# A change to a kernel

A Trainium2 kernel in raw Bass. Each change is traced through the code before it is run; then its result is given, and at the end why.

## The inputs

From the reference program:

~~~python
kernel_name = 'mk_conv_attn_hybrid_d2_conv_nhwc512_r4_e9dcb6'
~~~

The reference program's inputs, by name, type and shape:

~~~text
x: float32 [8, 48, 48, 128]
L0_conv_W_in: float32 [128, 512]
L0_conv_conv_k: float32 [3, 3, 1, 256]
L0_conv_W_xproj: float32 [256, 40]
L0_conv_W_dt: float32 [8, 256]
L0_conv_b_dt: float32 [256]
L0_conv_A_log: float32 [16]
L0_conv_Dskip: float32 [256]
L0_conv_W_dtN: float32 [256, 16]
L0_conv_b_dtN: float32 [16]
L0_conv_ln_g: float32 [256]
L0_conv_ln_b: float32 [256]
L0_conv_W_out: float32 [256, 128]
L0_conv_b_out: float32 [128]
L1_attn_norm_gamma: float32 [128]
L1_attn_w_qkv: float32 [384, 128]
L1_attn_w_out: float32 [128, 128]
L1_attn_out_gamma: float32 [128]
L1_ffn_Wg: float32 [128, 8]
L1_ffn_W1: float32 [8, 128, 384]
L1_ffn_W2: float32 [8, 384, 128]
L1_ffn_W3: float32 [8, 128, 384]
L1_ffn_b3: float32 [8, 384]
~~~

## The kernel

This version passes the check below. Parts that the changes do not touch are left out, as marked.

~~~python
from contextlib import ExitStack
import numpy as np
import concourse.bass as bass
from concourse import mybir
ALU = mybir.AluOpType
ACT = mybir.ActivationFunctionType
AX = mybir.AxisListType
# ... lines 8 to 13 stand in the diff
DI, NS, RK = 256, 16, 8
HV = DI // P
T = 384
ROWS = T // W
NC = L // T
TT = T // P
NT = L // P
JB = P // NS
NB = DI // JB
QD = 4
NH, DH = 8, 16
# ... lines 25 to 37 stand in the diff
    idx = np.arange(P)
    group = (idx[:, None] // 4 == idx[None, :] // 4).astype(np.float32) / 4
    heads = (idx[:, None] // DH == idx[None, :] // DH).astype(np.float32)
    mean = np.full((P, P), 1.0 / DI, np.float32)
# ... lines 42 to 50 stand in the diff
    with ExitStack() as ctx:
        def sb(name, shape, dt=F32):
            return ctx.enter_context(nc.sbuf_tensor(name, shape, dt))
# ... lines 54 to 60 stand in the diff
        w_z = sb("w_z", [P, DI])
        w_xp = sb("w_xp", [P, HV, RK + 2 * NS])
# ... lines 63 to 65 left out
        w_out = sb("w_out", [P, HV, D])
        b_out, ones = sb("b_out", [1, D]), sb("ones", [1, P])
        vecs = sb("vecs", [P, 16])
        w_qkv = sb("w_qkv", [P, 3 * D])
# ... lines 70 to 77 stand in the diff
        gx = sb("gx", [P, H + 2, W + 2])
        t1 = sb("t1", [P, NT, D])
        big_t = sb("big_t", [P, L])
        big_k = sb("big_k", [P, L])
        big_u = sb("big_u", [P, NT, D])
        qv = sb("qv", [P, 2, NT, D])
# ... lines 84 to 107 left out
        st = sb("st", [P, NT, 6])
        mv = sb("mv", [P, NT, 2])
        r1, r2, nb = (sb(n, [P, NT]) for n in ("r1", "r2", "nb"))
# ... lines 111 to 117 stand in the diff
        ps_dt, ps_x, ps_y, ps_conv = (psum(n) for n in ("ps_dt", "ps_x", "ps_y", "ps_conv"))
        ps_main, ps_h, ps_g, ps_sum = (psum(n) for n in ("ps_main", "ps_h", "ps_g", "ps_sum"))
        class Next:
            def __init__(self, j):
                self.j = j
        class Sem:
            def __init__(self, name, per, unit=1, first=0):
                self.sem = ctx.enter_context(nc.semaphore(name))
                self.per, self.unit, self.first = per, unit, first
            def at(self, i, k):
                if isinstance(i, Next):
                    return i.j * (self.per * self.unit) + (self.first + (self.per + k) * self.unit)
                return i * (self.per * self.unit) + (self.first + k * self.unit)
        banks = [ps_main, ps_h, ps_g, ps_sum]
        MAIN, HB, GB, SB = range(4)
# ... lines 133 to 135 left out
            scan_uses += [f"{name}{c + dc}" for name, n, dc in BESIDE if 0 <= c + dc < NC]
# ... lines 137 to 149 stand in the diff
            aux_of[name] = (b, aux_per[b])
            aux_per[b] += 1
        bank_names = ("main", "h", "g", "sum")
        aux_full = [Sem(f"{bank_names[b]}_full", aux_per[b]) for b in range(4)]
        aux_free = [Sem(f"{bank_names[b]}_free", aux_per[b], first=1) for b in range(4)]
        def aux(name):
            return banks[aux_of[name][0]]
        def free(i, name):
            b, k = aux_of[name]
            return aux_free[b].sem, aux_free[b].at(i, k)
        def full(i, name):
            b, k = aux_of[name]
            return aux_full[b].sem, aux_full[b].at(i, k + 1)
        def read(i, name):
            b, k = aux_of[name]
            return aux_free[b].sem, aux_free[b].at(i, k + 1)
        def fills(name):
            return aux_full[aux_of[name][0]].sem
        def frees(name):
            return aux_free[aux_of[name][0]].sem
# ... lines 170 to 176 left out
        SC = NB * NC
        s_const = Sem("s_const", 0)
        s_half = Sem("s_half", 0)
        s_clear, s_setup, s_rate = Sem("s_clear", 0), Sem("s_setup", 0), Sem("s_rate", 0)
# ... lines 181 to 189 left out
        s_dtread = Sem("s_dtread", SC, first=1)
        s_xrep = Sem("s_xrep", SC)
        s_xread = Sem("s_xread", SC, first=1)
# ... lines 193 to 202 left out
        s_xc = Sem("s_xc", 2 * NC, first=1)
        s_gn = Sem("s_gn", 2)
# ... lines 205 to 212 stand in the diff
        s_qexp = Sem("s_qexp", 1)
        s_q = Sem("s_q", 1)
        s_top, s_topexp = Sem("s_top", 1), Sem("s_topexp", 1)
        act_step, act_post = Sem("act_step", ACT_STEPS[0]), Sem("act_post", ACT_STEPS[1])
# ... lines 217 to 244 stand in the diff
                (state[:, 0:6, :].rearrange("p s t -> p (s t)"), a["conv_k"].broadcast_to([P, 9 * DI])),
                (w_xp[:, :, :], a["w_xp"].rearrange("(h p) n -> p h n", p=P)),
                (w_dtn[:, :, :], a["w_dtn"].rearrange("(h p) n -> p h n", p=P)),
                (w_dt[:, :], a["w_dt"]),
# ... lines 249 to 255 stand in the diff
            n_const = 16 * len(loads)
            def stack(i, c, k):
                s_full, dst_of = ((s_xstack, x_stack), (s_dtstack, dt_stack))[k]
                sp.wait_ge(s_lo.sem, s_lo.at(i, 2 * c + k + 1))
                for part in range(PARTS):
# ... lines 261 to 285 stand in the diff
            image(None, B - 1)
        @block.gpsimd
        def _(pool):
# ... lines 289 to 296 stand in the diff
                        k = NB * c + n
                        pool.wait_ge(s_state.sem, s_state.at(i, k + 1))
# ... lines 299 to 307 stand in the diff
            pe.wait_ge(s_clear.sem, N_CLEAR)
            pe.wait_ge(s_setup.sem, N_SETUP)
            def transposes(i, names, src):
                for g, name in enumerate(names):
                    pe.wait_ge(*free(i, name))
                    for k in range(TT):
                        ins = pe.transpose(aux(name)[:, P * k:P * k + P], src(TT * g + k), eye[:, :])
                    ins.then_inc(fills(name), 1)
# ... lines 316 to 318 left out
            def group_norm(i):
                for k, name in enumerate(("gm", "gv")):
                    pe.wait_ge(*free(i, name))
                    pe.wait_ge(s_gn.sem, s_gn.at(i, k + 1))
                    pe.matmul(aux(name)[:, 0:1], group[:, :], gmv[:, 2 * k:2 * k + 1], start=True, stop=True).then_inc(fills(name), 1)
            def halves(i, name, lhs, rhs, rows=P, inputs=()):
                pe.wait_ge(*free(i, name))
                for x in other_bank(name, *inputs):
                    pe.wait_ge(*read(i, x))
                for hf in range(HV):
                    ins = pe.matmul(aux(name)[0:rows, 0:T], lhs[:, hf, :], rhs[:, hf, :], start=hf == 0, stop=hf == HV - 1)
                ins.then_inc(fills(name), 1)
            def conv(i, c, hf, tap):
                if tap == 0:
                    pe.wait_ge(s_xc.sem, s_xc.at(i, 2 * c + hf))
# ... lines 334 to 398 left out
            def finish(i, c, name):
# ... lines 400 to 407 left out
                if name != "out":
                    src = y if name == "mean" else y_sq
# ... lines 410 to 443 left out
            def attend_context(i):
# ... lines 445 to 451 left out
                ins.then_inc(fills("ctx"), 1)
                pe.wait_ge(*free(i, "ctx2"))
                for x in other_bank("ctx2", "ctx"):
                    pe.wait_ge(*read(i, x))
                pe.matmul(aux("ctx2")[:, 0:D], ctx_t[:, :], w_proj[:, :], start=True, stop=True).then_inc(fills("ctx2"), 1)
            def attend_out(i):
                pe.wait_ge(s_q.sem, s_q.at(i, 1))
                transposes(i, [f"qT{g}" for g in range(NC)], lambda k: qv[:, 0, k, :])
                for g in range(NC):
                    name = f"ao{g}"
                    pe.wait_ge(*free(i, name))
                    for x in other_bank(name, "ctx2", f"qT{g}"):
                        pe.wait_ge(*read(i, x))
# ... lines 465 to 467 left out
                    ins.then_inc(fills(name), 1)
            def route(i):
                for g in range(NC):
                    name = f"uT{g}"
                    pe.wait_ge(s_xn.sem, s_xn.at(i, 2 * NC + g + 1))
                    pe.wait_ge(*free(i, name))
                    for k in range(TT):
                        ins = pe.transpose(aux(name)[:, P * k:P * k + P], big_u[:, TT * g + k, :], eye[:, :])
                    ins.then_inc(fills(name), 1)
                pe.wait_ge(*free(i, "logit"))
                for x in other_bank("logit", *(f"uT{g}" for g in range(NC))):
                    pe.wait_ge(*read(i, x))
# ... lines 480 to 503 stand in the diff
                    for tap in range(9):
                        conv(i, c, hf, tap)
            def first(i, lo, hi):
# ... lines 507 to 526 left out
            with pe.Fori(0, B - 1) as j:
# ... lines 528 to 533 left out
                first(i, 0, 6)
                attend_out(j)
                convs(i, 1)
# ... lines 537 to 560 stand in the diff
            act.wait_ge(s_rate.sem, 2)
# ... lines 562 to 566 left out
            def tie(j, ins):
                count[1] += 1
                ins.then_inc(act_post.sem, 1)
                act.wait_ge(act_post.sem, act_post.at(j, count[1]))
# ... lines 571 to 574 left out
            def evacuate(i, name, dst, src, func=ACT.Copy, **kw):
                act.wait_ge(*full(i, name))
                act.activation(dst, src, func, **kw).then_inc(frees(name), 1)
            roots = [0]
            def root(j, buf):
# ... lines 580 to 582 left out
                act.activation(buf, buf, ACT.Exp, scale=-0.5).then_inc(s_root.sem, 1)
            def load(i):
                logs()
                act.wait_ge(aux_free[MAIN].sem, aux_free[MAIN].at(i, 0))
                image = i.j + 1 if isinstance(i, Next) else i
                rows = a["x"][bass.ds(image, 1)].rearrange("o (k p) d -> p (o k) d", p=P)
# ... lines 589 to 595 stand in the diff
                    evacuate(i, f"xT{g}", gx[:, 1 + ROWS * g:1 + ROWS * g + ROWS, 1:1 + W],
                             aux(f"xT{g}")[:, 0:T].rearrange("p (r w) -> p r w", w=W))
            def group_norm(i):
                group_var = gmv[:, 5:6]
                act.wait_ge(*read(i, "gv"))
                link(i, act.activation(group_var, group_var, ACT.Ln))
                act.activation(group_var, group_var, ACT.Exp, scale=-0.5).then_inc(s_groot.sem, 1)
            def copy_conv(i, c, hf):
# ... lines 604 to 606 left out
                act.activation(xc[:, c % 3, hf, :], ps_conv[:, 0:T], ACT.Copy).then_inc(s_xc.sem, 1)
            def copy_C(i, c):
                if c >= 2:
                    act.wait_ge(s_prod.sem, s_prod.at(i, NB * (c - 1)))
                evacuate(i, f"C{c}", c_rep[:, c % 2, :], aux(f"C{c}")[:, 0:T])
            def copy_B(i, c):
                if c >= 1:
                    act.wait_ge(*read(i, f"dtN{c - 1}"))
# ... lines 615 to 621 left out
            def softplus(i, c, k):
                if k == 0:
                    act.wait_ge(*read(i, f"dt1{c}"))
# ... lines 625 to 634 left out
            def first_part(i, c, k):
# ... lines 636 to 642 left out
                src = dt if k else xc[:, c % 3]
# ... lines 644 to 684 left out
            def finish(i, c, n):
# ... lines 686 to 688 left out
                    inverse_root(i, c, n - 11)
# ... lines 690 to 701 stand in the diff
                    act.wait_ge(s_dtrep.sem, s_dtrep.at(i, k + 1))
                    if k >= 2:
                        act.wait_ge(s_state.sem, s_state.at(i, k - 1))
                    act.activation(decay[:, n % 2, :], ps_dt[:, 0:T], ACT.Exp, scale=decay_rate).then_inc(s_dtread.sem, 1)
# ... lines 706 to 719 left out
            def normalise(i, k, src, dst):
                act.wait_ge(s_coef.sem, s_coef.at(i, k + 1))
                for g in range(NC):
                    for t in range(TT * g, TT * g + TT):
                        ins = act.activation(dst[:, t, :], src[:, t, :], ACT.Identity, bias=nb[:, t:t + 1], scale=r1[:, t:t + 1])
                    ins.then_inc(s_xn.sem, 1)
# ... lines 726 to 729 left out
            def attend_project(i):
# ... lines 731 to 734 left out
                act.wait_ge(s_out.sem, s_out.at(i, 0))
# ... lines 736 to 738 left out
            def attend_context(i):
                for g in (NC - 3, NC - 2, NC - 1):
                    act.wait_ge(*read(i, f"kT{g}"))
                act.wait_ge(s_kmax.sem, s_kmax.at(i, 1))
                act.activation(big_k[:, :], big_k[:, :], ACT.Exp, bias=k_col[:, 0:1], accum_out=k_col[:, 1:2]).then_inc(s_kexp.sem, 1)
                act.wait_ge(s_qsub.sem, s_qsub.at(i, 1))
                act.activation(qv[:, 0], qv[:, 0], ACT.Exp).then_inc(s_qexp.sem, 1)
# ... lines 746 to 752 left out
            def attend_norm(i):
                root(i, r1[:, :])
                ao = big_k[:, :].rearrange("p (k d) -> p k d", d=D)
                normalise(i, 1, ao, ao)
            def route(i):
                root(i, r1[:, :])
                normalise(i, 2, acc, big_u)
                for g in range(NC):
# ... lines 761 to 766 stand in the diff
            def first(i, lo, hi):
# ... lines 768 to 786 left out
            with act.Fori(0, B - 1) as j:
# ... lines 788 to 796 left out
                first(i, 0, 6)
# ... lines 798 to 800 left out
                first(i, 6, 13)
# ... lines 802 to 810 stand in the diff
            count[:], roots[0] = (0, 0), 0
# ... lines 812 to 814 left out
            attend_context(j)
# ... lines 816 to 823 stand in the diff
        @block.vector
        def _(dve):
            dve.wait_ge(s_const.sem, n_const)
            for k, (dst, src) in enumerate(((w_b, w_xp[:, :, RK:RK + NS]), (w_c, w_xp[:, :, RK + NS:RK + 2 * NS]), (w_n, w_dtn[:, :, :]))):
                for hf in range(HV):
                    dve.tensor_copy(dst[:, hf, :].rearrange("p (n j) -> p n j", j=JB),
                                    src[:, hf, :].unsqueeze(2).broadcast_to([P, NS, JB])).then_inc(s_setup.sem, 1)
            taps = state[:, 0:6, :].rearrange("p s t -> p (s t)").rearrange("p (k d) -> p k d", d=DI)
            for tap in range(9):
                dve.tensor_tensor(w_conv[:, tap, :], y[:, 0, 0:DI], taps[:, tap, :], ALU.mult).then_inc(s_setup.sem, 1)
            dve.tensor_scalar(w_qkv[:, :], w_qkv[:, :], norm_gamma, None, ALU.mult).then_inc(s_setup.sem, 1)
            dve.tensor_copy(copy[:, :, :].rearrange("p (s b) m -> p s (b m)", s=2), prod[0:32 * PARTS, 0:2, 0:256]).then_inc(s_setup.sem, 1)
            dve.wait_ge(s_clear.sem, N_CLEAR)
            dve.wait_ge(s_setup.sem, N_SETUP)
            dve.tensor_scalar(vecs[:, 4:8], vecs[:, 4:8], 0.5, None, ALU.mult).then_inc(s_half.sem, 1)
# ... lines 839 to 843 left out
            def tie(j, ins):
                count[1] += 1
                ins.then_inc(dve_post.sem, 1)
                dve.wait_ge(dve_post.sem, dve_post.at(j, count[1]))
            def turn(i):
                for g in range(NC):
                    dve.wait_ge(*read(i, f"xT{g}"))
# ... lines 851 to 876 left out
            def project(i, c, n):
                if n in (2, 14):
                    k = 0 if n == 2 else 1
                    src = dt if k else xc[:, c % 3]
# ... lines 881 to 990 left out
            def attend_context(i):
# ... lines 992 to 1005 left out
                dve.tensor_tensor(q, q, q_max[:, :].unsqueeze(2).broadcast_to([P, NT * NH, DH]), ALU.mult).then_inc(s_q.sem, 1)
                dve.wait_ge(*full(i, "ctx"))
                dve.tensor_tensor(ctx_t[:, :], aux("ctx")[:, 0:D], heads[:, :], ALU.mult).then_inc(frees("ctx"), 1)
                dve.wait_ge(*full(i, "ctx2"))
                dve.tensor_scalar(ctx_o[:, :], aux("ctx2")[:, 0:D], k_col[:, 3:4], DH ** -0.5, ALU.mult, ALU.mult).then_inc(frees("ctx2"), 1)
            def attend_norm(i):
                for g in (NC - 3, NC - 2, NC - 1):
                    dve.wait_ge(*read(i, f"ao{g}"))
                ao = big_k[:, :].rearrange("p (k d) -> p k d", d=D)
                stats(i, 1, ao)
                dve.wait_ge(s_xn.sem, s_xn.at(i, 2 * NC))
                tie(i, dve.tensor_tensor(ao, ao, out_gamma[:, :].unsqueeze(1).broadcast_to([P, NT, D]), ALU.mult))
                tie(i, dve.tensor_tensor(acc, t1[:, :, :], ao, ALU.add))
            def route(i):
                stats(i, 2, acc)
                dve.wait_ge(*full(i, "logit"))
                dve.tensor_copy(logit[:, :, :].rearrange("p k e -> p (k e)"), aux("logit")[:, 0:NT * NE])
                for t in range(NT):
                    ins = dve.max(top[:, t, :], aux("logit")[:, NE * t:NE * t + NE])
                ins.then_inc(frees("logit"), 1)
                dve.wait_ge(*read(i, "logit"))
                dve.tensor_tensor(gw[:, 0, :], top[:, :, 1], top[:, :, 0], ALU.subtract).then_inc(s_top.sem, 1)
                for t in range(NT):
                    ins = dve.max_index(where[:, t, :], top[:, t, :], logit[:, t, :])
                tie(i, ins)
                tie(i, dve.tensor_copy(place[:, :, :], where[:, :, :]))
                dve.wait_ge(s_topexp.sem, s_topexp.at(i, 1))
                tie(i, dve.tensor_scalar(gw[:, 1, :], gw[:, 0, :], 1.0, None, ALU.add))
# ... lines 1034 to 1065 stand in the diff
            def scans(i, j):
                for c in range(NC):
                    scan(i, c, j)
                for n in range(NB):
# ... lines 1070 to 1075 left out
            with dve.Fori(0, B - 1) as j:
# ... lines 1077 to 1082 left out
                first(i, 0, 6)
                attend_norm(j)
                first(i, 6, 13)
# ... lines 1086 to 1092 stand in the diff
            count[:], roots[0] = (0, 0), 0
            attend_start(j)
# ... lines 1095 to 1104 stand in the diff
    from concourse import mybir as _mybir
    from concourse.bass_utils import run_bass_kernel_spmd as _run
    v = {k: _np.asarray(x) for k, x in v.items()}
    s, t, f = "L0_conv_", "L1_attn_", "L1_ffn_"
    halves = lambda x: x.reshape(HV, P).T
    states = lambda x: _np.repeat(x, JB).reshape(P, 1)
    arrays = {
        "x": v["x"].reshape(B, L, D), "w_in": v[s + "W_in"], "conv_k": v[s + "conv_k"].reshape(1, 9 * DI),
        "w_xp": v[s + "W_xproj"], "w_dt": v[s + "W_dt"], "w_dtn": v[s + "W_dtN"], "w_out": v[s + "W_out"],
        "b_out": v[s + "b_out"].reshape(1, D),
        "vecs": _np.concatenate([halves(v[s + "b_dt"]), halves(v[s + "Dskip"]), halves(v[s + "ln_g"]), halves(v[s + "ln_b"]),
# ... lines 1116 to 1123 stand in the diff
    given, aps = {}, {}
    for name in _ORDER:
        x = _np.ascontiguousarray(arrays[name])
# ... lines 1127 to 1132 left out
~~~

## The check

Each version is built for the chip and then run in the instruction-level simulator with its race detector on. The run must end, and the outputs must be finite and agree with the reference within bounds. A version can fail by a data race, a semaphore race, a deadlock, NaN or inf, wrong values, a read of memory that it has not written, or a refusal by the build. The simulator fills memory that was never written with NaN and refuses most reads of bytes that still belong to an earlier tile.

## Change 1, to the kernel above

~~~diff
--- before.py
+++ after.py
@@ -8,6 +8,7 @@
 F32 = mybir.dt.float32
 BF16 = mybir.dt.bfloat16
 U32 = mybir.dt.uint32
+I32 = mybir.dt.int32
 P = 128
 B, H, W, D = 8, 48, 48, 128
 L = H * W
@@ -25,13 +26,17 @@
 NE, F = 8, 384
 MF = F // P
 PARTS = 3
-N_CLEAR, N_SETUP = 3, 17
-ACT_STEPS, DVE_STEPS = (13,4), (63,45)
+N_CLEAR, N_SETUP = 4, 17
+ACT_STEPS, DVE_STEPS = (13,4), (63,58)
 BESIDE = (("dtr", 0, 1), ("dt0", 2, 1), ("dt1", 4, 1), ("mean", 7, -1), ("var", 10, -1), ("B", 12, 1), ("dtN", 14, 1),
           ("C", 16, 1), ("out", 18, -1), ("z0", 20, 1), ("z1", 24, 1))
 CONV_AT = (1, 12)
 FOLD_LAG = 3
-GROUP = 4
+TOP = 2
+NU = (TOP * L + NE * (P - 1)) // P
+NSC = TOP * NT
+TILE0, TILE_STEP, GATHER0 = NSC + 4, 3, 174
+WS = 3
 HS = 8
 def constants():
     eye = np.eye(P, dtype=np.float32)
@@ -42,9 +47,12 @@
     r = np.arange(32 * PARTS) % 32
     copy = np.stack([(r[:, None] == JB * b + idx[None, :] % JB) for b in range(4)], 1)
     fold = np.stack([(JB * b + idx[:, None] % JB == np.arange(32)[None, :]) for b in range(4)], 1)
-    iota = np.broadcast_to(np.arange(NE, dtype=np.float32), (P, NE))
+    iota = np.broadcast_to(np.arange(NU, dtype=np.float32), (P, NU))
+    before = (idx[:, None] < idx[None, :]).astype(np.float32)
+    running = np.broadcast_to(np.tile((np.arange(NT) > 0).astype(np.float32), NE), (P, NE * NT))
     return {
-        "eye": eye, "group": group, "heads": heads, "mean": mean, "iota": np.ascontiguousarray(iota),
+        "eye": eye, "group": group, "heads": heads, "mean": mean, "iota": np.ascontiguousarray(iota), "before": before,
+        "full": np.ones((P, P), np.float32), "running": np.ascontiguousarray(running),
         "copy": np.ascontiguousarray(copy.astype(np.float32)), "fold": np.ascontiguousarray(fold.astype(np.float32)),
     }
 def build(nc, a):
@@ -54,7 +62,8 @@
         def psum(name):
             return ctx.enter_context(nc.psum_tensor(name, [P, 512], F32))
         eye, group, heads, mean = (sb(n, [P, P]) for n in ("eye", "group", "heads", "mean"))
-        iota = sb("iota", [P, NE])
+        before, full_ones = sb("before", [P, P]), sb("full_ones", [P, P])
+        iota, running = sb("iota", [P, NU]), sb("running", [P, NE, NT])
         fold = sb("fold", [P, 4, 32])
         copy = sb("copy", [32 * PARTS, 4, P], BF16)
         w_conv = sb("w_conv", [P, 9, DI])
@@ -70,8 +79,7 @@
         w_proj = sb("w_proj", [P, D])
         out_gamma = sb("out_gamma", [P, D])
         w_gate = sb("w_gate", [P, NE])
-        b3 = sb("b3", [P, NE, MF])
-        w1, w3, w2 = (sb(n, [P, 2, F]) for n in ("w1", "w3", "w2"))
+        w_exp = sb("w_exp", [P, WS, 3 * F + MF])
         b_dt, d_skip, ln_g, ln_b = (vecs[:, 2 * k:2 * k + 2] for k in range(4))
         b_dtn, decay_rate, eps_ln, norm_gamma = (vecs[:, k:k + 1] for k in (8, 9, 10, 11))
         x_tok = sb("x_tok", [P, NT, D])
@@ -111,7 +119,13 @@
         q_max, q_sum = sb("q_max", [P, NT * NH]), sb("q_sum", [P, NT * NH])
         k_col = sb("k_col", [P, 4])
         ctx_t, ctx_o = sb("ctx_t", [P, D]), sb("ctx_o", [P, D])
-        logit, top, gate, pick = (sb(n, [P, NT, NE]) for n in ("logit", "top", "gate", "pick"))
+        logit, top = (sb(n, [P, NT, NE]) for n in ("logit", "top"))
+        each = [big_k[:, NE * NT * k:NE * NT * (k + 1)].rearrange("p (e t) -> p e t", e=NE) for k in range(7)]
+        chosen, (both_of, upto, earlier, rank, picked) = each[0:TOP], each[TOP:]
+        tally = sb("tally", [P, 4, NE])
+        owner = big_k[:, NE * NT * 7:NE * NT * 7 + NU * NE].rearrange("p (u e) -> p u e", e=NE)
+        tile_expert, expert_of = sb("tile_expert", [P, NU]), sb("expert_of", [P, NU], I32)
+        pos, row_of = sb("pos", [P, TOP, NT]), sb("row_of", [P, NSC], I32)
         where = sb("where", [P, NT, NE], U32)
         place = sb("place", [P, NT, NE])
         gw = sb("gw", [P, 4, NT])
@@ -137,13 +151,12 @@
         scan_uses += [f"{name}{NC - 1}" for name, n, dc in BESIDE if dc == -1]
         attn_uses = [f"xnT{g}" for g in range(NC)] + [f"kT{g}" for g in range(NC)] + [f"qv{g}" for g in range(NT // 2)]
         attn_uses += [f"ek{g}" for g in range(NC)] + ["ctx", "ctx2"] + [f"qT{g}" for g in range(NC)]
-        attn_uses += [f"ao{g}" for g in range(NC)] + [f"uT{g}" for g in range(NC)] + ["logit"]
-        MO = NE * NC * MF
+        attn_uses += [f"ao{g}" for g in range(NC)] + [f"uT{g}" for g in range(NC)] + ["logit", "rank"]
         placed = [(name, MAIN) for name in scan_uses]
         placed += [(name, (HB, GB, SB)[n % 3]) for n, name in enumerate(attn_uses)]
-        for u in range(MO):
-            placed += [(f"h{u}", HB), (f"g{u}", GB)]
-        placed += [(f"moe{g}", SB) for g in range(NE * NC)]
+        placed += [("T0", HB)]
+        for u in range(NU):
+            placed += [(f"h{u}", HB), (f"g{u}", GB), (f"moe{u}", SB)] + [(f"T{u + 1}", HB)] * (u + 1 < NU)
         aux_of = {}
         aux_per = [0] * 4
         for name, b in placed:
@@ -205,8 +218,14 @@
         s_var = Sem("s_var", 4)
         s_root = Sem("s_root", 4)
         s_groot = Sem("s_groot", 1)
-        s_htanh = Sem("s_htanh", MO)
-        s_gated = Sem("s_gated", MO)
+        s_htanh = Sem("s_htanh", NU)
+        s_sorted = Sem("s_sorted", 2)
+        s_init = Sem("s_init", 0)
+        s_scatter = Sem("s_scatter", NSC, 16)
+        s_uload = Sem("s_uload", NU, 16, first=16)
+        s_ostore = Sem("s_ostore", NU, 16)
+        s_gather = Sem("s_gather", NSC, 16)
+        s_added = Sem("s_added", 1, first=1)
         s_coef = Sem("s_coef", 3)
         s_xn = Sem("s_xn", 3 * NC)
         s_qsub = Sem("s_qsub", 1)
@@ -217,28 +236,32 @@
         dve_step, dve_post = Sem("dve_step", DVE_STEPS[0]), Sem("dve_post", DVE_STEPS[1])
         s_kmax = Sem("s_kmax", 1)
         s_kexp = Sem("s_kexp", 1)
-        s_w = [Sem(f"s_w{b}", NE // 2, 48) for b in range(2)]
+        s_w = [Sem(f"s_w{b}", (NU + WS - 1 - b) // WS, 16) for b in range(WS)]
         s_out = Sem("s_out", 1, 16, first=16)
         acc = qv[:, 0]
-        hidden = qv[:, 1].rearrange("p k d -> p (k d)").rearrange("p (s t) -> p s t", t=T)
-        silu = big_k[:, :].rearrange("p (s t) -> p s t", t=T)
-        HID = L // T
-        SLOTS = SC + GROUP + 1
-        assert GROUP * NE * NC == SC
-        def unit_at(k):
-            return MF * (k // GROUP) + k % GROUP if k < SC and k % GROUP < MF else None
-        def sums_at(k):
-            return k // GROUP - 1 if k % GROUP == GROUP - 1 and k >= GROUP else None
-        def add_at(k):
-            return k // GROUP - 2 if k % GROUP == 0 and k >= 2 * GROUP else None
+        qv_rest = qv[:, 1].rearrange("p k d -> p (k d)").rearrange("p (s t) -> p s t", t=F)
+        HID = 4
+        hidden, silu = qv_rest[:, 0:HID], qv_rest[:, HID:HID + 2]
+        tiles = big_t[:, :].rearrange("p (s d) -> p s d", d=D)
+        UIN = 4
+        u_in, u_t, u_out = tiles[:, 0:UIN], tiles[:, UIN:UIN + 3], tiles[:, UIN + 3:2 * UIN + 3]
+        gathered = (big_u[:, :, :], big_k[:, :].rearrange("p (k d) -> p k d", d=D))
+        rows_in = nc.dram_tensor("rows_in", [NU * P, D], F32, kind="Internal").ap()
+        rows_out = nc.dram_tensor("rows_out", [NU * P, D], F32, kind="Internal").ap()
+        def tile_at(k, shift):
+            u, r = divmod(k - TILE0 - shift, TILE_STEP)
+            return u if r == 0 and 0 <= u < NU else None
+        assert TILE0 + TILE_STEP * NU + 4 <= GATHER0 <= SC
         block = ctx.enter_context(nc.Block())
         n_const = 0
+        N_INIT = 16 * -(-NU // NT)
         @block.sync
         def _(sp):
             nonlocal n_const
             loads = [
                 (eye[:, :], a["eye"]), (group[:, :], a["group"]), (heads[:, :], a["heads"]), (mean[:, :], a["mean"]),
-                (iota[:, :], a["iota"]), (fold[:, :, :], a["fold"]),
+                (iota[:, :], a["iota"]), (before[:, :], a["before"]), (full_ones[:, :], a["full"]),
+                (running[:, :, :], a["running"].rearrange("p (e t) -> p e t", e=NE)), (fold[:, :, :], a["fold"]),
                 (prod[0:32 * PARTS, 0:2, 0:256].rearrange("p s t -> p s t"),
                  a["copy"].rearrange("p (s b) m -> p s (b m)", s=2)),
                 (y[:, 0, 0:DI], a["w_in"][:, 0:DI]), (w_z[:, :], a["w_in"][:, DI:2 * DI]),
@@ -249,7 +272,7 @@
                 (w_out[:, :, :], a["w_out"].rearrange("(h p) n -> p h n", p=P)),
                 (b_out[:, :], a["b_out"]), (vecs[:, 0:10], a["vecs"]), (vecs[:, 11:12], a["norm_gamma"]),
                 (w_qkv[:, :], a["w_qkv"]), (w_proj[:, :], a["w_proj"]), (out_gamma[:, :], a["out_gamma"].broadcast_to([P, D])),
-                (w_gate[:, :], a["w_gate"]), (b3[:, :, :], a["b3"]),
+                (w_gate[:, :], a["w_gate"]),
             ]
             for dst, src in loads:
                 sp.dma_start(dst, src).then_inc(s_const.sem, 16)
@@ -261,25 +284,33 @@
                     for q in range(QD):
                         dst = dst_of[32 * part:32 * part + 32, c % 2].rearrange("p (h q) t -> p h q t", q=QD)[:, :, q, :]
                         sp.dma_start(dst, parts[32 * q:32 * q + 32, part]).then_inc(s_full.sem, 16)
-            def weights(j, e):
-                if e < 2:
-                    sp.wait_ge(aux_free[SB].sem, aux_free[SB].at(j, 0))
-                else:
-                    sp.wait_ge(*read(j, f"moe{NC * (e - 1) - 1}"))
-                for dst, src in ((w1, a["w1"]), (w3, a["w3"])):
-                    sp.dma_start(dst[:, e % 2, :], src[e]).then_inc(s_w[e % 2].sem, 16)
-                sp.dma_start(w2[:, e % 2, :].rearrange("p (m d) -> p m d", m=MF),
-                             a["w2"][e].rearrange("(m p) d -> p m d", p=P)).then_inc(s_w[e % 2].sem, 16)
+            def load_tile(j, u):
+                if u == 0:
+                    sp.wait_ge(s_scatter.sem, s_scatter.at(j, NSC))
+                if u >= UIN:
+                    sp.wait_ge(*full(j, f"T{u - UIN}"))
+                sp.dma_start(u_in[:, u % UIN, :], rows_in[P * u:P * u + P, :]).then_inc(s_uload.sem, 16)
+            def store_tile(j, u):
+                if u == 0:
+                    sp.wait_ge(s_added.sem, s_added.at(j, 0))
+                sp.wait_ge(*read(j, f"moe{u}"))
+                sp.dma_start(rows_out[P * u:P * u + P, :], u_out[:, u % UIN, :]).then_inc(s_ostore.sem, 16)
             def image(i, j):
                 for k in range(-NB, SC):
                     c, n = k // NB + 1, k % NB
-                    if j is not None and k == -NB:
-                        weights(j, 0)
-                        weights(j, 1)
                     if i is not None and c < NC and n in (6, 17):
                         stack(i, c, 0 if n == 6 else 1)
-                    if j is not None and k >= SC // NE and k % (SC // NE) == 6 and k // (SC // NE) + 1 < NE:
-                        weights(j, k // (SC // NE) + 1)
+                    if j is not None:
+                        if tile_at(k, -4) is not None:
+                            load_tile(j, tile_at(k, -4))
+                        if tile_at(k, 4) is not None:
+                            store_tile(j, tile_at(k, 4))
+            sp.wait_ge(s_clear.sem, N_CLEAR)
+            zeros = rows_in.rearrange("(k p) d -> p k d", p=P)
+            for k in range(0, NU, NT):
+                n = min(NT, NU - k)
+                sp.dma_start(zeros[:, k:k + n, :], big_u[:, 0:n, :]).then_inc(s_init.sem, 16)
+            sp.wait_ge(s_init.sem, N_INIT)
             image(0, None)
             with sp.Fori(0, B - 1) as j:
                 image(Next(j), j)
@@ -289,8 +320,27 @@
             pool.memset(gx[:, :, :], 0.0).then_inc(s_clear.sem, 1)
             pool.memset(ones[:, :], 1.0).then_inc(s_clear.sem, 1)
             pool.memset(eps_ln, 1e-5).then_inc(s_clear.sem, 1)
+            pool.memset(big_u[:, :, :], 0.0).then_inc(s_clear.sem, 1)
             pool.wait_ge(s_clear.sem, N_CLEAR)
-            def products(i):
+            pool.wait_ge(s_init.sem, N_INIT)
+            def scatter(j, g):
+                if g == 0:
+                    pool.wait_ge(s_xn.sem, s_xn.at(j, 3 * NC))
+                    pool.wait_ge(s_sorted.sem, s_sorted.at(j, 2))
+                    pool.wait_ge(s_uload.sem, s_uload.at(j, 0))
+                pool.indirect_dma_start(rows_in, bass.IndirectOffsetOnAxis(ap=row_of[:, g:g + 1], axis=0),
+                                        big_u[:, g % NT, :], None).then_inc(s_scatter.sem, 16)
+            def gather(j, g):
+                if g == 0:
+                    pool.wait_ge(s_ostore.sem, s_ostore.at(j, NU))
+                pool.indirect_dma_start(gathered[g // NT][:, g % NT, :], None, rows_out,
+                                        bass.IndirectOffsetOnAxis(ap=row_of[:, g:g + 1], axis=0)).then_inc(s_gather.sem, 16)
+            def experts(j, k):
+                if k < NSC:
+                    scatter(j, k)
+                if 0 <= k - GATHER0 < NSC:
+                    gather(j, k - GATHER0)
+            def products(i, j):
                 for c in range(NC):
                     pool.wait_ge(*read(i, f"C{c}"))
                     for n in range(NB):
@@ -299,9 +349,15 @@
                         if k >= HS:
                             pool.wait_ge(s_fold.sem, s_fold.at(i, (k - HS) // QD + 1))
                         pool.tensor_tensor(prod[:, n % HS, :], state[:, n % HS, :], c_rep[:, c % 2, :], ALU.mult).then_inc(s_prod.sem, 1)
-            products(0)
+                        if j is not None:
+                            experts(j, k)
+            products(0, None)
             with pool.Fori(0, B - 1) as j:
-                products(Next(j))
+                products(Next(j), j)
+                for k in range(SC, GATHER0 + NSC):
+                    experts(j, k)
+            for k in range(GATHER0 + NSC):
+                experts(B - 1, k)
         @block.tensor
         def _(pe):
             pe.wait_ge(s_const.sem, n_const)
@@ -480,24 +536,38 @@
                 for k in range(NT):
                     ins = pe.matmul(aux("logit")[:, NE * k:NE * k + NE], big_t[:, P * k:P * k + P], w_gate[:, :], start=True, stop=True)
                 ins.then_inc(fills("logit"), 1)
+            def sort(i):
+                pe.wait_ge(s_sorted.sem, s_sorted.at(i, 1))
+                pe.wait_ge(*free(i, "rank"))
+                o = aux("rank")[:, 0:NE * NT]
+                pe.matmul(o, before[:, :], both_of[:, :, :], start=True, stop=False)
+                pe.matmul(o, full_ones[:, :], earlier[:, :, :], start=False, stop=True)
+                pe.matmul(aux("rank")[:, NE * NT:NE * NT + NE], full_ones[:, :], upto[:, :, NT - 1],
+                          start=True, stop=True).then_inc(fills("rank"), 1)
             def experts(j, k):
-                u, s = unit_at(k), sums_at(k)
+                u = tile_at(k, 0)
                 if u is not None:
-                    e, g, m = u // (NC * MF), u // MF % NC, u % MF
-                    if u % (NC * MF) == 0:
-                        pe.wait_ge(s_w[e % 2].sem, s_w[e % 2].at(j, e // 2 + 1))
-                    for name, w in ((f"h{u}", w1), (f"g{u}", w3)):
+                    pe.wait_ge(*read(j, f"T{u}"))
+                    pe.wait_ge(s_w[u % WS].sem, s_w[u % WS].at(j, u // WS + 1))
+                    for name, o in ((f"h{u}", 0), (f"g{u}", F)):
                         pe.wait_ge(*free(j, name))
-                        pe.matmul(aux(name)[:, 0:T], w[:, e % 2, P * m:P * m + P], big_t[:, T * g:T * g + T],
-                                  start=True, stop=True).then_inc(fills(name), 1)
-                if s is not None:
-                    e, name = s // NC, f"moe{s}"
+                        for m in range(MF):
+                            ins = pe.matmul(aux(name)[:, P * m:P * m + P], w_exp[:, u % WS, o + P * m:o + P * m + P],
+                                            u_t[:, u % 3, :], start=True, stop=True)
+                        ins.then_inc(fills(name), 1)
+                u = tile_at(k, -2)
+                if u is not None:
+                    pe.wait_ge(s_uload.sem, s_uload.at(j, u + 1))
+                    pe.wait_ge(*free(j, f"T{u}"))
+                    pe.transpose(aux(f"T{u}")[:, 0:P], u_in[:, u % UIN, :], eye[:, :]).then_inc(fills(f"T{u}"), 1)
+                u = tile_at(k, 2)
+                if u is not None:
+                    name = f"moe{u}"
                     pe.wait_ge(*free(j, name))
-                    pe.wait_ge(*read(j, f"g{MF * s + MF - 1}"))
-                    for t in range(TT):
-                        for m in range(MF):
-                            ins = pe.matmul(aux(name)[:, P * t:P * t + P], hidden[:, (MF * s + m) % HID, P * t:P * t + P],
-                                            w2[:, e % 2, P * m:P * m + P], start=m == 0, stop=m == MF - 1)
+                    pe.wait_ge(*read(j, f"g{u}"))
+                    for m in range(MF):
+                        ins = pe.matmul(aux(name)[:, 0:P], hidden[:, u % HID, P * m:P * m + P],
+                                        w_exp[:, u % WS, 2 * F + P * m:2 * F + P * m + P], start=m == 0, stop=m == MF - 1)
                     ins.then_inc(fills(name), 1)
             def convs(i, c):
                 for hf in range(HV):
@@ -537,24 +607,25 @@
                 first(i, 6, 13)
                 route(j)
                 first(i, 13, NB)
+                sort(j)
                 scans(i, j)
-                for k in range(SC, SLOTS):
-                    experts(j, k)
             j = B - 1
             attend_project(j)
             attend_context(j)
             attend_out(j)
             route(j)
-            for k in range(SLOTS):
+            sort(j)
+            for k in range(SC):
                 experts(j, k)
         @block.scalar
         def _(act):
-            for s in (*aux_free, s_dtread, s_xread, s_xc, s_out):
+            for s in (s_uload, s_added, *aux_free, s_dtread, s_xread, s_xc, s_out):
                 act.sem_inc(s.sem, s.first)
             act.wait_ge(s_const.sem, n_const)
             act.wait_ge(s_clear.sem, N_CLEAR)
             act.wait_ge(s_setup.sem, N_SETUP)
             act.wait_ge(s_half.sem, 1)
+            act.wait_ge(s_init.sem, N_INIT)
             act.activation(y_rs[:, 0:1], decay_rate, ACT.Exp).then_inc(s_rate.sem, 1)
             act.wait_ge(s_rate.sem, 1)
             act.activation(decay_rate, y_rs[:, 0:1], ACT.Copy, scale=-1.0).then_inc(s_rate.sem, 1)
@@ -589,7 +660,7 @@
                 for c in range(NC):
                     act.dma_start(x_tok[:, TT * c:TT * c + TT, :], rows[:, TT * c:TT * c + TT, :]).then_inc(s_x.sem, 16)
             def store(j):
-                act.wait_ge(aux_free[SB].sem, aux_free[SB].at(j, aux_per[SB]))
+                act.wait_ge(s_added.sem, s_added.at(j, 1))
                 act.dma_start(a["out"][bass.ds(j, 1)].rearrange("o (k p) d -> p (o k) d", p=P), acc).then_inc(s_out.sem, 16)
             def turn(i):
                 for g in range(NC):
@@ -690,12 +761,28 @@
                 if n == 14:
                     affine(i, c)
             def experts(j, k):
-                u = unit_at(k)
+                u = tile_at(k, -5)
                 if u is not None:
+                    e = act.value_load(expert_of[0:1, u:u + 1], min_val=0, max_val=NE - 1)
+                    if u < WS:
+                        act.wait_ge(aux_free[SB].sem, aux_free[SB].at(j, 0))
+                    else:
+                        act.wait_ge(*full(j, f"moe{u - WS}"))
+                    act.dma_start(w_exp[:, u % WS, :], a["w_exp"][bass.ds(e, 1)].rearrange("o p f -> p (o f)")).then_inc(s_w[u % WS].sem, 16)
+                u = tile_at(k, 0)
+                if u is not None:
+                    act.wait_ge(*full(j, f"h{u}"))
                     if u >= 2:
                         act.wait_ge(*read(j, f"g{u - 2}"))
-                    act.wait_ge(*full(j, f"h{u}"))
-                    act.activation(silu[:, u % 2, :], aux(f"h{u}")[:, 0:T], ACT.Tanh, scale=0.5).then_inc(s_htanh.sem, 1)
+                    act.activation(silu[:, u % 2, :], aux(f"h{u}")[:, 0:F], ACT.Tanh, scale=0.5).then_inc(s_htanh.sem, 1)
+                u = tile_at(k, -1)
+                if u is not None:
+                    evacuate(j, f"T{u}", u_t[:, u % 3, :], aux(f"T{u}")[:, 0:P])
+                u = tile_at(k, 3)
+                if u is not None:
+                    if u >= UIN:
+                        act.wait_ge(s_ostore.sem, s_ostore.at(j, u - UIN + 1))
+                    evacuate(j, f"moe{u}", u_out[:, u % UIN, :], aux(f"moe{u}")[:, 0:P])
             def scan(i, c, j):
                 for n in range(NB):
                     k = NB * c + n
@@ -761,6 +848,8 @@
                     evacuate(i, f"uT{g}", big_t[:, T * g:T * g + T], aux(f"uT{g}")[:, 0:T])
                 act.wait_ge(s_top.sem, s_top.at(i, 1))
                 act.activation(gw[:, 0, :], gw[:, 0, :], ACT.Exp).then_inc(s_topexp.sem, 1)
+            def sort(i):
+                act.wait_ge(s_sorted.sem, s_sorted.at(i, 2))
             def convs(i, c):
                 for hf in range(HV):
                     copy_conv(i, c, hf)
@@ -802,9 +891,8 @@
                 route(j)
                 tanhs()
                 first(i, 13, NB)
+                sort(j)
                 scans(i, j)
-                for k in range(SC, SLOTS):
-                    experts(j, k)
                 store(j)
             assert count == [ACT_STEPS[0], ACT_STEPS[1]], count
             j = B - 1
@@ -816,8 +904,9 @@
             attend_out(j)
             attend_norm(j)
             route(j)
+            sort(j)
             tanhs()
-            for k in range(SLOTS):
+            for k in range(SC):
                 experts(j, k)
             store(j)
             act.wait_ge(s_out.sem, 16 * (B + 1))
@@ -1034,32 +1123,58 @@
                 tie(i, dve.reciprocal(gw[:, 2, :], gw[:, 1, :]))
                 tie(i, dve.tensor_scalar(gw[:, 2, :], gw[:, 2, :], 0.5, None, ALU.mult))
                 tie(i, dve.tensor_tensor(gw[:, 3, :], gw[:, 2, :], gw[:, 0, :], ALU.mult))
-                for k, dst in enumerate((gate, pick)):
-                    tie(i, dve.tensor_tensor(dst[:, :, :], place[:, :, k:k + 1].broadcast_to([P, NT, NE]),
-                                              iota[:, :].unsqueeze(1).broadcast_to([P, NT, NE]), ALU.is_equal))
-                    tie(i, dve.tensor_tensor(dst[:, :, :], dst[:, :, :], gw[:, 2 + k, :].unsqueeze(2).broadcast_to([P, NT, NE]), ALU.mult))
-                tie(i, dve.tensor_tensor(gate[:, :, :], gate[:, :, :], pick[:, :, :], ALU.add))
+                for k in range(TOP):
+                    ins = dve.tensor_tensor(chosen[k], place[:, :, k].unsqueeze(1).broadcast_to([P, NE, NT]),
+                                            iota[:, 0:NE].unsqueeze(2).broadcast_to([P, NE, NT]), ALU.is_equal)
+                    tie(i, ins)
+                tie(i, dve.tensor_tensor(both_of[:, :, :], chosen[0], chosen[1], ALU.add))
+                flat = lambda v: v[:, :, :].rearrange("p e t -> p (e t)")
+                tie(i, dve.tensor_tensor_scan(flat(upto), flat(running), flat(both_of), 0.0, ALU.mult, ALU.add))
+                dve.tensor_tensor(earlier[:, :, :], upto[:, :, :], both_of[:, :, :], ALU.subtract).then_inc(s_sorted.sem, 1)
+                dve.wait_ge(*full(i, "rank"))
+                tie(i, dve.tensor_copy(tally[:, 0, :], aux("rank")[:, NE * NT:NE * NT + NE]))
+                tie(i, dve.tensor_scalar(tally[:, 3, :], tally[:, 0, :], 1.0 / P, None, ALU.mult))
+                tie(i, dve.tensor_tensor(picked[:, :, :], tally[:, 3, :].unsqueeze(2).broadcast_to([P, NE, NT]),
+                                         iota[:, 0:NT].unsqueeze(1).broadcast_to([P, NE, NT]), ALU.is_gt))
+                tie(i, dve.tensor_reduce(tally[:, 1, :], picked[:, :, :], AX.X, ALU.add))
+                tie(i, dve.tensor_tensor_scan(tally[:, 2, :], full_ones[:, 0:NE], tally[:, 1, :], 0.0, ALU.mult, ALU.add))
+                tie(i, dve.tensor_tensor(tally[:, 3, :], tally[:, 2, :], tally[:, 1, :], ALU.subtract))
+                tie(i, dve.tensor_scalar(tally[:, 3, :], tally[:, 3, :], float(P), None, ALU.mult))
+                dve.tensor_tensor(rank[:, :, :], aux("rank")[:, 0:NE * NT].rearrange("p (e t) -> p e t", e=NE),
+                                  tally[:, 3, :].unsqueeze(2).broadcast_to([P, NE, NT]), ALU.add).then_inc(frees("rank"), 1)
+                dve.wait_ge(*read(i, "rank"))
+                for k in range(TOP):
+                    tie(i, dve.tensor_tensor(picked[:, :, :], chosen[k], rank[:, :, :], ALU.mult))
+                    tie(i, dve.tensor_reduce(pos[:, k, :], picked[:, :, :].rearrange("p e t -> p t e"), AX.X, ALU.add))
+                tie(i, dve.tensor_copy(row_of[:, :], pos[:, :, :].rearrange("p k t -> p (k t)")))
+                tie(i, dve.tensor_tensor(owner[:, :, :], iota[:, :].unsqueeze(2).broadcast_to([P, NU, NE]),
+                                         tally[:, 2, :].unsqueeze(1).broadcast_to([P, NU, NE]), ALU.is_ge))
+                tie(i, dve.tensor_reduce(tile_expert[:, :], owner[:, :, :], AX.X, ALU.add))
+                dve.tensor_scalar(expert_of[:, :], tile_expert[:, :], float(NE - 1), None, ALU.min).then_inc(s_sorted.sem, 1)
             def experts(j, k):
-                u, s = unit_at(k), add_at(k)
+                u = tile_at(k, 0)
                 if u is not None:
-                    e, m = u // (NC * MF), u % MF
                     dve.wait_ge(s_htanh.sem, s_htanh.at(j, u + 1))
-                    dve.scalar_tensor_tensor(out=silu[:, u % 2, :], in0=silu[:, u % 2, :], scalar=1.0, in1=aux(f"h{u}")[:, 0:T],
+                    dve.scalar_tensor_tensor(out=silu[:, u % 2, :], in0=silu[:, u % 2, :], scalar=1.0, in1=aux(f"h{u}")[:, 0:F],
                                              op0=ALU.add, op1=ALU.mult).then_inc(frees(f"h{u}"), 1)
                     dve.wait_ge(*full(j, f"g{u}"))
                     dve.wait_ge(*read(j, f"h{u}"))
                     if u >= HID:
-                        dve.wait_ge(*full(j, f"moe{u // MF - HID // MF}"))
-                    dve.scalar_tensor_tensor(out=hidden[:, u % HID, :], in0=aux(f"g{u}")[:, 0:T], scalar=b3[:, e, m:m + 1],
-                                             in1=silu[:, u % 2, :], op0=ALU.add, op1=ALU.mult).then_inc(frees(f"g{u}"), 1)
-                if s is not None:
-                    e, g, name = s // NC, s % NC, f"moe{s}"
-                    dve.wait_ge(*full(j, name))
-                    for n in range(TT):
-                        t = TT * g + n
-                        ins = dve.scalar_tensor_tensor(out=acc[:, t, :], in0=aux(name)[:, P * n:P * n + P], scalar=gate[:, t, e:e + 1],
-                                                       in1=acc[:, t, :], op0=ALU.mult, op1=ALU.add)
-                    ins.then_inc(frees(name), 1)
+                        dve.wait_ge(*full(j, f"moe{u - HID}"))
+                    for m in range(MF):
+                        o = slice(P * m, P * m + P)
+                        ins = dve.scalar_tensor_tensor(out=hidden[:, u % HID, o], in0=aux(f"g{u}")[:, o],
+                                                       scalar=w_exp[:, u % WS, 3 * F + m:3 * F + m + 1],
+                                                       in1=silu[:, u % 2, o], op0=ALU.add, op1=ALU.mult)
+                    ins.then_inc(frees(f"g{u}"), 1)
+                g = k - GATHER0 - 2
+                if 0 <= g < NSC:
+                    n, t = g // NT, g % NT
+                    dve.wait_ge(s_gather.sem, s_gather.at(j, g + 1))
+                    ins = dve.scalar_tensor_tensor(out=acc[:, t, :], in0=gathered[n][:, t, :], scalar=gw[:, 2 + n, t:t + 1],
+                                                   in1=acc[:, t, :], op0=ALU.mult, op1=ALU.add)
+                    if g == NSC - 1:
+                        ins.then_inc(s_added.sem, 1)
             def first(i, lo, hi):
                 for n in range(lo, hi):
                     project(i, 0, n)
@@ -1086,7 +1201,7 @@
                 route(j)
                 first(i, 13, NB)
                 scans(i, j)
-                for k in range(SC, SLOTS):
+                for k in range(SC, GATHER0 + NSC + 2):
                     experts(j, k)
             assert count == [DVE_STEPS[0], DVE_STEPS[1]], count
             j = B - 1
@@ -1095,10 +1210,10 @@
             attend_context(j)
             attend_norm(j)
             route(j)
-            for k in range(SLOTS):
+            for k in range(GATHER0 + NSC + 2):
                 experts(j, k)
 _ORDER = ["x", "w_in", "conv_k", "w_xp", "w_dt", "w_dtn", "w_out", "b_out", "vecs", "norm_gamma", "w_qkv", "w_proj",
-          "out_gamma", "w_gate", "w1", "w2", "w3", "b3", "eye", "group", "heads", "mean", "iota", "copy", "fold"]
+          "out_gamma", "w_gate", "w_exp", "before", "full", "running", "eye", "group", "heads", "mean", "iota", "copy", "fold"]
 def kernel(**v):
     import numpy as _np
     import concourse.bacc as _bacc
@@ -1116,8 +1231,8 @@
                                  states(v[s + "b_dtN"]), states(v[s + "A_log"])], axis=1),
         "norm_gamma": v[t + "norm_gamma"].reshape(P, 1), "w_qkv": v[t + "w_qkv"].T, "w_proj": v[t + "w_out"].T,
         "out_gamma": v[t + "out_gamma"].reshape(1, D), "w_gate": v[f + "Wg"],
-        "w1": v[f + "W1"], "w2": v[f + "W2"], "w3": v[f + "W3"],
-        "b3": v[f + "b3"].reshape(NE, MF, P).transpose(2, 0, 1),
+        "w_exp": _np.concatenate([v[f + "W1"], v[f + "W3"], v[f + "W2"].reshape(NE, MF, P, D).transpose(0, 2, 1, 3).reshape(NE, P, F),
+                                  v[f + "b3"].reshape(NE, MF, P).transpose(0, 2, 1)], axis=2),
         **constants(),
     }
     nc = _bacc.Bacc("TRN2", target_bir_lowering=False, num_devices=1, dynamic_dma_scratch_size=4096)
~~~

### Trace

1. The diff in order.
- Constants: N_CLEAR 4, DVE post steps 45→58, NU, NSC, TILE0, TILE_STEP, GATHER0, WS; `iota` widened to NU; new `before`, `full`, `running`.
- SBUF: `w_exp` [P,3,1155] replaces w1/w3/w2/b3; `each` and `owner` alias big_k; `tally`, `row_of`, `expert_of`, `pos` are new.
- Banks: "rank" joins attn_uses; T/h on HB, g on GB, moe on SB.
- Semaphores: s_sorted, s_init, s_scatter, s_uload, s_ostore, s_gather, s_added; s_w in three.
- Sync: zero fill of rows_in, tile loads and stores. Pool: big_u memset, scatters, gathers.
- PE: `sort`, per-tile experts; `sort(j)` after `first(i, 13, NB)`.
- Scalar: weight loads by `value_load`, evacuations, `sort`. Vector: the sort written inside `route`, new adds. Host: w_exp.

2. Sizes. L = 2304, NT = 18, NC = 6, NB = 32, SC = 192. NSC = 36, NU = 5624 // 128 = 43, TILE0 = 40. The assert gives 40 + 129 + 4 = 173 ≤ 174 ≤ 192. The big_k views end at 8·144 = 1152 minus one view for the owner start: 7·144 = 1008, plus 344 = 1352 ≤ 2304. Tile slots need 11 of 18. qv_rest has 2304/384 = 6 slots, 4 hidden and 2 silu. All fit.

3. Counts. Removed ties: 2·2 + 1 = 5. Added: 2 chosen, both_of, scan (4); tally copy, scale, picked, reduce, scan, subtract, scale (7); 2·2 for pos (4); row_of, owner, tile_expert (3). That is 18, and 45 − 5 + 18 = 58, as declared. The Pool memsets now number 4 = N_CLEAR. s_sorted gets one increment at `earlier` and one at `expert_of`: 2.

4. Arithmetic of the sort. `before[k,m]` is 1 for k < m, so the first matmul counts lower partitions and the second adds earlier tiles. Does the third matmul with start=True destroy the first 144 columns? The Trainium skill on PSUM says first_mm clears written bits, not data, and the earlier group has ended, so the data stays. Tile count is the number of t in 0..17 with n/128 > t, the ceiling; the start is 128 times the exclusive sum. Values agree with a correct dispatch.

5. Tile pipeline. Weights at k = 35+3u, load 36+3u, T 38+3u, its copy 39+3u, h/g 40+3u, moe 42+3u, copy 43+3u, store 44+3u. HB order is T0, h0, T1, h1; PE issues k=38 T0, 40 h0, 41 T1, 43 h1, in agreement. Last u = 42: store at 170, before gather at 174. w_exp slot u%3 is refilled after `full(moe{u-3})`, which follows the g read that uses the b3 columns. Closed.

6. Where does each engine meet "rank" in the Fori body? Vector: `first(i, 6, 13)`, `route(j)`, `first(i, 13, NB)`, `scans`. The sort lines stand inside `route`, so `dve.wait_ge(*full(i, "rank"))` comes before Vector's `first(i, 13, NB)`. PE: `route(j)`, `first(i, 13, NB)`, `sort(j)`. The only filler of "rank" is thus after PE's `first(i, 13, NB)`. Question: does that PE stretch need anything Vector gives later?

7. PE's part from 13 on, by BESIDE: dtN at 14, C at 16, z0 at 20, z1 at 24, all for chunk 0 of the next image, all in the one MAIN bank. C0 directly follows dtN0 among MAIN's uses, so C0 needs dtN0 released. Who releases dtN0? The line is left out. One printed line bears on it: `copy_B` on Scalar waits `read(i, f"dtN{c - 1}")` before refilling the B copy. So the dtN reader also appears to use the B copy, a product of two tensors; Scalar's activation takes only per-partition scale and bias, and GpSimd cannot reach PSUM. Vector is the engine that fits.

8. Could Vector release dtN0 before `route`? PE issues dtN at 14, after its own `route(j)`. PE's `route` needs big_u from Scalar's `normalise`, which needs s_coef from Vector's `stats(i, 2, acc)` in Vector's `route`. A Vector wait for dtN0 before `route` would have locked the old kernel, so the release must come after `route`, in `first(i, 13, NB)` or later.

9. Trace at j = 0, next image 1. Vector: logit, top, gates, chosen, `earlier` → s_sorted = 1, then halts on rank. PE: logit, then dtN0 fills MAIN, then C0 waits MAIN for the dtN0 release. Vector cannot issue it. PE never reaches `sort(0)`. Scalar waits for C0 to be full; Pool waits `read(i, "C0")`; Sync waits for scatters. A closed ring. The final image, where `route` and `sort` are adjacent, has no such ring, but it is never reached.

10. Other places. PE waits `s_uload.at(j, u+1)` while loads 0..2 may all be in flight on s_uload; the Trainium skill on DMA warns that a later DMA's early increments can fill such a count. The same question applies to s_gather, waited one gather at a time. That is a possible semaphore race.

11. `acc[:, t]` is updated at g = t and again at g = t + 18; only g = 35 increments a semaphore. For t = 17 the slots are 193 and 211, both in the tail without scan work, so no printed semaphore orders the pair on Vector. Seventeen other adds stand between. A possible data race, also later than step 9.

12. rows_in: zeroed from big_u after s_clear; Scalar and Pool wait N_INIT = 16·3 = 48, so the writes of the zero fill precede use. Row reuse waits `s_uload.at(j, 0)`; `store_tile` waits s_added before rows_out reuse. Closed.

13. Ranking: the ring of steps 6 to 9 comes in the first Fori trip on every schedule, resting on the inferred release of dtN by Vector. The shared DMA counts and unordered adds come later. The forecast is a hang, with some doubt because the releasing line is left out.

Verdict before the run: it deadlocks (chance of passing: 22 in 100).

### Result

The version deadlocked.

~~~text
DeadlockException: Deadlock detected!
simulate(): machine quiescent with 15 timeline(s) still parked — deadlock:
  Core 0: DVE waits for PE, PE waits for ACT, ACT waits for DVE.
  The program has branches, so an instruction said to be still to come may never run.
  Core 0: DVE is stuck at I-16482 (TensorCopy, kernel.py:1135): h_full (Sem101) is 16 and must be >= 17. PE I-4561 (Matmult, kernel.py:481) adds 1 on each pass of its loop, and PE is stuck in that loop at I-4982; 205 more instructions would add to it.
  Core 0: PE is stuck at I-4982 (Matmult, kernel.py:415): main_free (Sem104) is 87 and must be >= 88. ACT I-10086 (Activation, kernel.py:648) adds 1 on each pass of its loop, and ACT is stuck in that loop at I-10400; 73 more instructions would add to it.
  Core 0: ACT is stuck at I-10400 (Activation, kernel.py:718): s_rest (Sem119) is 13 and must be >= 14. DVE I-16255 (TensorTensor, kernel.py:971) adds 1 on each pass of its loop, and DVE is stuck in that loop at I-16482; 11 more instructions would add to it.
  Core 0: SP is stuck at I-262 (DMACopy, kernel.py:286): s_lo (Sem121) is 13 and must be >= 14. DVE I-16257 (T
~~~

## Trying a fix

Steps 6 to 9 found this ring: DVE waits at h_full 16 of 17 for "rank". PE is short of main_free 88, to which ACT adds, and ACT is short of s_rest 14, which DVE adds, so the ring that the message prints passes through ACT.

~~~diff
--- before.py
+++ after.py
@@ -1132,4 +1132,5 @@
                 tie(i, dve.tensor_tensor_scan(flat(upto), flat(running), flat(both_of), 0.0, ALU.mult, ALU.add))
                 dve.tensor_tensor(earlier[:, :, :], upto[:, :, :], both_of[:, :, :], ALU.subtract).then_inc(s_sorted.sem, 1)
+            def sort(i):
                 dve.wait_ge(*full(i, "rank"))
                 tie(i, dve.tensor_copy(tally[:, 0, :], aux("rank")[:, NE * NT:NE * NT + NE]))
@@ -1201,4 +1202,5 @@
                 route(j)
                 first(i, 13, NB)
+                sort(j)
                 scans(i, j)
                 for k in range(SC, GATHER0 + NSC + 2):
@@ -1211,4 +1213,5 @@
             attend_norm(j)
             route(j)
+            sort(j)
             for k in range(GATHER0 + NSC + 2):
                 experts(j, k)
~~~

Vector now supplies all of `first(i, 13, NB)` before it waits for "rank", as PE and Scalar already do before their `sort(j)`. The 58 post steps and the two increments of s_sorted keep their numbers, and big_k is likely untouched by that stretch. The hidden risks are loads, stores and gathers in flight on shared semaphores, and unordered adds into acc. They weigh heavily against a pass. Chance of passing: 35 in 100.

The patched version failed with a semaphore race.

~~~text
SemaphoreRace: SP (I-325) increments semaphore 147:s_uload from 32 to 48 and is not ordered after PE (I-5378)'s wait for it >= 32, which can be met by SP (I-309) (incremented it to 32) and also by this update: on hardware the wait may pass after either.
~~~

### A second try, on top of the first

The first fault is gone: the run is past "rank" and shows the race that step 10 called possible. PE's wait for s_uload >= 32 counts load 0 (16 + 16, SP I-309). SP I-325, load 1, then adds 32 to 48; up to UIN loads go out before `full(T0)` holds SP back, so it is ordered after neither. Change 1 put all loads on one count. s_ostore, waited at `u - UIN + 1`, and s_gather, waited at `g + 1`, have the same slip. Here each slot gets its own semaphore, reused only behind the wait on its last transfer. Loads and stores already have that order; gathers have none, so every add now raises s_added and a gather waits for the add four earlier. That count also orders the two adds into one acc tile from step 11.

~~~diff
--- before.py
+++ after.py
@@ -38,4 +38,5 @@
 TILE0, TILE_STEP, GATHER0 = NSC + 4, 3, 174
 WS = 3
+UIN, GW = 4, 4
 HS = 8
 def constants():
@@ -223,8 +224,8 @@
         s_init = Sem("s_init", 0)
         s_scatter = Sem("s_scatter", NSC, 16)
-        s_uload = Sem("s_uload", NU, 16, first=16)
-        s_ostore = Sem("s_ostore", NU, 16)
-        s_gather = Sem("s_gather", NSC, 16)
-        s_added = Sem("s_added", 1, first=1)
+        s_uload = [Sem(f"s_uload{b}", (NU + UIN - 1 - b) // UIN, 16, first=16) for b in range(UIN)]
+        s_ostore = [Sem(f"s_ostore{b}", (NU + UIN - 1 - b) // UIN, 16) for b in range(UIN)]
+        s_gather = [Sem(f"s_gather{b}", (NSC + GW - 1 - b) // GW, 16) for b in range(GW)]
+        s_added = Sem("s_added", NSC, first=1)
         s_coef = Sem("s_coef", 3)
         s_xn = Sem("s_xn", 3 * NC)
@@ -244,5 +245,4 @@
         hidden, silu = qv_rest[:, 0:HID], qv_rest[:, HID:HID + 2]
         tiles = big_t[:, :].rearrange("p (s d) -> p s d", d=D)
-        UIN = 4
         u_in, u_t, u_out = tiles[:, 0:UIN], tiles[:, UIN:UIN + 3], tiles[:, UIN + 3:2 * UIN + 3]
         gathered = (big_u[:, :, :], big_k[:, :].rearrange("p (k d) -> p k d", d=D))
@@ -290,10 +290,10 @@
                 if u >= UIN:
                     sp.wait_ge(*full(j, f"T{u - UIN}"))
-                sp.dma_start(u_in[:, u % UIN, :], rows_in[P * u:P * u + P, :]).then_inc(s_uload.sem, 16)
+                sp.dma_start(u_in[:, u % UIN, :], rows_in[P * u:P * u + P, :]).then_inc(s_uload[u % UIN].sem, 16)
             def store_tile(j, u):
                 if u == 0:
                     sp.wait_ge(s_added.sem, s_added.at(j, 0))
                 sp.wait_ge(*read(j, f"moe{u}"))
-                sp.dma_start(rows_out[P * u:P * u + P, :], u_out[:, u % UIN, :]).then_inc(s_ostore.sem, 16)
+                sp.dma_start(rows_out[P * u:P * u + P, :], u_out[:, u % UIN, :]).then_inc(s_ostore[u % UIN].sem, 16)
             def image(i, j):
                 for k in range(-NB, SC):
@@ -328,12 +328,16 @@
                     pool.wait_ge(s_xn.sem, s_xn.at(j, 3 * NC))
                     pool.wait_ge(s_sorted.sem, s_sorted.at(j, 2))
-                    pool.wait_ge(s_uload.sem, s_uload.at(j, 0))
+                    for s in s_uload:
+                        pool.wait_ge(s.sem, s.at(j, 0))
                 pool.indirect_dma_start(rows_in, bass.IndirectOffsetOnAxis(ap=row_of[:, g:g + 1], axis=0),
                                         big_u[:, g % NT, :], None).then_inc(s_scatter.sem, 16)
             def gather(j, g):
                 if g == 0:
-                    pool.wait_ge(s_ostore.sem, s_ostore.at(j, NU))
+                    for s in s_ostore:
+                        pool.wait_ge(s.sem, s.at(j, s.per))
+                if g >= GW:
+                    pool.wait_ge(s_added.sem, s_added.at(j, g - GW + 1))
                 pool.indirect_dma_start(gathered[g // NT][:, g % NT, :], None, rows_out,
-                                        bass.IndirectOffsetOnAxis(ap=row_of[:, g:g + 1], axis=0)).then_inc(s_gather.sem, 16)
+                                        bass.IndirectOffsetOnAxis(ap=row_of[:, g:g + 1], axis=0)).then_inc(s_gather[g % GW].sem, 16)
             def experts(j, k):
                 if k < NSC:
@@ -558,5 +562,5 @@
                 u = tile_at(k, -2)
                 if u is not None:
-                    pe.wait_ge(s_uload.sem, s_uload.at(j, u + 1))
+                    pe.wait_ge(s_uload[u % UIN].sem, s_uload[u % UIN].at(j, u // UIN + 1))
                     pe.wait_ge(*free(j, f"T{u}"))
                     pe.transpose(aux(f"T{u}")[:, 0:P], u_in[:, u % UIN, :], eye[:, :]).then_inc(fills(f"T{u}"), 1)
@@ -620,5 +624,5 @@
         @block.scalar
         def _(act):
-            for s in (s_uload, s_added, *aux_free, s_dtread, s_xread, s_xc, s_out):
+            for s in (*s_uload, s_added, *aux_free, s_dtread, s_xread, s_xc, s_out):
                 act.sem_inc(s.sem, s.first)
             act.wait_ge(s_const.sem, n_const)
@@ -661,5 +665,5 @@
                     act.dma_start(x_tok[:, TT * c:TT * c + TT, :], rows[:, TT * c:TT * c + TT, :]).then_inc(s_x.sem, 16)
             def store(j):
-                act.wait_ge(s_added.sem, s_added.at(j, 1))
+                act.wait_ge(s_added.sem, s_added.at(j, NSC))
                 act.dma_start(a["out"][bass.ds(j, 1)].rearrange("o (k p) d -> p (o k) d", p=P), acc).then_inc(s_out.sem, 16)
             def turn(i):
@@ -782,5 +786,5 @@
                 if u is not None:
                     if u >= UIN:
-                        act.wait_ge(s_ostore.sem, s_ostore.at(j, u - UIN + 1))
+                        act.wait_ge(s_ostore[u % UIN].sem, s_ostore[u % UIN].at(j, u // UIN))
                     evacuate(j, f"moe{u}", u_out[:, u % UIN, :], aux(f"moe{u}")[:, 0:P])
             def scan(i, c, j):
@@ -1172,9 +1176,10 @@
                 if 0 <= g < NSC:
                     n, t = g // NT, g % NT
-                    dve.wait_ge(s_gather.sem, s_gather.at(j, g + 1))
+                    dve.wait_ge(s_gather[g % GW].sem, s_gather[g % GW].at(j, g // GW + 1))
+                    if g >= NT:
+                        dve.wait_ge(s_added.sem, s_added.at(j, g - NT + 1))
                     ins = dve.scalar_tensor_tensor(out=acc[:, t, :], in0=gathered[n][:, t, :], scalar=gw[:, 2 + n, t:t + 1],
                                                    in1=acc[:, t, :], op0=ALU.mult, op1=ALU.add)
-                    if g == NSC - 1:
-                        ins.then_inc(s_added.sem, 1)
+                    ins.then_inc(s_added.sem, 1)
             def first(i, lo, hi):
                 for n in range(lo, hi):
~~~

The slot counts are 11, 11, 11 and 10 for loads and stores and 9 each for gathers, and each reuse now follows the wait on its predecessor. Pool at slot k waits for Vector's add of slot k - 2, which needs only an earlier gather, so no ring is seen. The risks are nine more semaphores, an unseen fault in the sort's values, and a data race on big_k, big_t or the row buffers that the first two faults hid. Chance of passing: 66 in 100.

The patched version passed the check.

The check's pass confirms the order of the sort and of the s_uload counts; the patched version was not run on a chip. No run tested the s_ostore, s_gather or s_added hunks alone. The patch cures both reported faults. It also adds an order: a gather now waits for the add four earlier. That wait already orders two adds into one acc tile, so the one at `g >= NT` is extra.

## Why change 1 failed

The rule of the first fault is the code's own: an engine's stream passes a wait on another engine only when that engine meets it, and that engine's filler must not need work placed behind the wait. "rank" is entry 48 of attn_uses, 48 % 3 = 0, the seventeenth use of HB. Before the change no such exchange stood between `route(j)` and `first(i, 13, NB)`. The same streams would hang a chip (not run).

The rule of the second fault: an increment that a wait did not count, but that could meet the wait in place of one that it counted, is safe only when it is ordered after the wait or after the increments that the wait counted. Nothing orders DMAs across engines, so where a wait counts only the first of two loads in flight on one semaphore, the second meets neither condition. The Trainium skill on DMA gives a way to keep to the rule: one semaphore per in-flight slot. The old kernel kept to it for its two weight slots: each had its own semaphore, `s_w[e % 2]`, and from expert 2 on a refill waited for the read of the last result of expert `e - 2`, the one that had used the slot before.

The trace in hindsight. The forecast was right. Step 6 decided it, by comparing the places of the "rank" wait on Vector and PE.

Step 9 is false in "Scalar waits for C0 to be full": ACT is parked on s_rest 13, needing 14. It is also false in "Sync waits for scatters": SP is parked on s_lo 13, needing 14.

Steps 7 and 8 guessed, from left-out lines, that Vector frees dtN0; the message names an ACT Activation for main_free, with Vector reached through s_rest. That Activation is only one of at least 74 instructions that add to main_free, and no printed line shows which of them was owed, so the message does not rule out a direct dtN0 release. Vector's missing work behind the "rank" wait is shown, by s_rest and s_lo.

The second run confirmed the doubt of step 10 for s_uload. For s_gather that doubt, and the one of step 11 about acc, were never reported by a run; the patched version orders both. Step 10 left out s_ostore, whose wait at `u - UIN + 1` has the same form.

To carry over. When a new cross-engine exchange is placed in interleaved per-engine streams, compare where each engine's stream puts its wait and its filler, and check whether the work between them on one engine needs the work after the wait on the other. Then look, at each wait on a DMA semaphore, for a transfer that the wait does not count and that is ordered neither after the wait nor after the transfers that it counts.
